# SP queue: schedule of the token-row list prefetches across the attention steps, and the matching fetch counts

A Trainium2 kernel in raw Bass, reviewed for correctness before it was run.

## The reference

~~~python
import numpy as np
import jax
import jax.numpy as jnp
def _softmax(x, axis=-1):
    return jax.nn.softmax(x, axis=axis)
def _gelu(x):
    return jax.nn.gelu(x, approximate=True)
def _silu(x):
    return jax.nn.silu(x)
def _sigmoid(x):
    return jax.nn.sigmoid(x)
def _layernorm(x, axis=-1, eps=1e-05):
    m = jnp.mean(x, axis=axis, keepdims=True)
    v = jnp.var(x, axis=axis, keepdims=True)
    return (x - m) / jnp.sqrt(v + eps)
def _scatter_add(tgt, idx, src, axis=0):
    return tgt.at[idx].add(src)
def _segment_sum(src, seg, n):
    return jax.ops.segment_sum(src, seg, n)
kernel_name = 'mk_seq_preln_d1_jaxref_r8_ceba30'
def setup_inputs(seed: int=0):
    np.random.seed(seed)
    _w = jnp.asarray
    def _L0_attn_setup():
        import jax, jax.numpy as jnp
        import numpy as np
        H = 16
        EPS_DEN = 1e-06
        def _decay_scan(x, decay, init):
            xT = jnp.moveaxis(x, 2, 0)
            def step(s, xt):
                s = decay * s + xt
                return (s, s)
            _, ys = jax.lax.scan(step, init, xT)
            return jnp.moveaxis(ys, 0, 2)
        def _phi(z):
            return jax.nn.elu(z) + 1.0
        def _reference_tuple_inner(x, w_qkv, w_out, decay_param):
            B, T, Hid = x.shape
            D = Hid // H
            qkv = x @ w_qkv
            q, k, v = jnp.split(qkv, 3, axis=-1)
            def to_bhtd(t):
                return t.reshape(B, T, H, D).transpose(0, 2, 1, 3)
            q = _phi(to_bhtd(q))
            k = _phi(to_bhtd(k))
            v = to_bhtd(v)
            decay = jax.nn.sigmoid(decay_param).reshape(1, H, 1)
            init = jnp.zeros((B, H, D), dtype=x.dtype)
            running_kv = _decay_scan(k * v, decay, init)
            running_ksum = _decay_scan(k, decay, init)
            den = jnp.clip(jnp.sum(q * running_ksum, axis=-1, keepdims=True), EPS_DEN, None)
            out = q * running_kv / den
            out = out.transpose(0, 2, 1, 3).reshape(B, T, Hid) @ w_out
            new_kv = running_kv[:, :, -1, :]
            new_ksum = running_ksum[:, :, -1, :]
            return (out, new_kv, new_ksum)
        key = jax.random.key(seed)
        k1, k2, k3 = jax.random.split(key, 3)
        x = jax.random.normal(k1, (2, 512, 256), dtype=jnp.float32)
        w_qkv = jax.random.normal(k2, (256, 768), dtype=jnp.float32) * 0.02
        w_out = jax.random.normal(k3, (256, 256), dtype=jnp.float32) * 0.02
        decay_param = jnp.full((H,), 0.95, dtype=jnp.float32)
        return {'x': x, 'w_qkv': w_qkv, 'w_out': w_out, 'decay_param': decay_param}
    _L0_attn_in = _L0_attn_setup()
    def _L0_ffn_setup():
        import jax, jax.numpy as jnp
        import numpy as np
        B, S, H = (1, 64, 256)
        I = 192
        E = 32
        K = 4
        SCALE = 1.8
        key = jax.random.key(seed)
        ks = jax.random.split(key, 9)
        init = lambda k, shape: jax.random.normal(k, shape, jnp.float32) * (1.0 / np.sqrt(shape[-1]))
        return {'x': jax.random.normal(ks[0], (B, S, H), jnp.float32), 'router_w': init(ks[1], (E, H)), 'router_b': jnp.zeros((E,), jnp.float32), 'gate_w': init(ks[2], (E, I, H)), 'up_w': init(ks[3], (E, I, H)), 'down_w': init(ks[4], (E, H, I)), 'shared_gate_w': init(ks[5], (I, H)), 'shared_up_w': init(ks[6], (I, H)), 'shared_down_w': init(ks[7], (H, I))}
    _L0_ffn_in = _L0_ffn_setup()
    _d = {'L0_attn_x': _L0_attn_in['x'], 'L0_attn_w_qkv': _L0_attn_in['w_qkv'], 'L0_attn_w_out': _L0_attn_in['w_out'], 'L0_attn_decay_param': _L0_attn_in['decay_param'], 'L0_ffn_router_w': _L0_ffn_in['router_w'], 'L0_ffn_router_b': _L0_ffn_in['router_b'], 'L0_ffn_gate_w': _L0_ffn_in['gate_w'], 'L0_ffn_up_w': _L0_ffn_in['up_w'], 'L0_ffn_down_w': _L0_ffn_in['down_w'], 'L0_ffn_shared_gate_w': _L0_ffn_in['shared_gate_w'], 'L0_ffn_shared_up_w': _L0_ffn_in['shared_up_w'], 'L0_ffn_shared_down_w': _L0_ffn_in['shared_down_w']}
    _x0 = _d['L0_attn_x']
    _d['L0_attn_x'] = jax.random.normal(jax.random.fold_in(jax.random.key(seed), 1), (8, 512, 256), dtype=_x0.dtype)
    del _x0
    return _d
def reference(L0_attn_x, L0_attn_w_qkv, L0_attn_w_out, L0_attn_decay_param, L0_ffn_router_w, L0_ffn_router_b, L0_ffn_gate_w, L0_ffn_up_w, L0_ffn_down_w, L0_ffn_shared_gate_w, L0_ffn_shared_up_w, L0_ffn_shared_down_w):
    def _L0_attn_ref(x, w_qkv, w_out, decay_param):
        import jax, jax.numpy as jnp
        import numpy as np
        H = 16
        EPS_DEN = 1e-06
        def _decay_scan(x, decay, init):
            xT = jnp.moveaxis(x, 2, 0)
            def step(s, xt):
                s = decay * s + xt
                return (s, s)
            _, ys = jax.lax.scan(step, init, xT)
            return jnp.moveaxis(ys, 0, 2)
        def _phi(z):
            return jax.nn.elu(z) + 1.0
        def _reference_tuple_inner(x, w_qkv, w_out, decay_param):
            B, T, Hid = x.shape
            D = Hid // H
            qkv = x @ w_qkv
            q, k, v = jnp.split(qkv, 3, axis=-1)
            def to_bhtd(t):
                return t.reshape(B, T, H, D).transpose(0, 2, 1, 3)
            q = _phi(to_bhtd(q))
            k = _phi(to_bhtd(k))
            v = to_bhtd(v)
            decay = jax.nn.sigmoid(decay_param).reshape(1, H, 1)
            init = jnp.zeros((B, H, D), dtype=x.dtype)
            running_kv = _decay_scan(k * v, decay, init)
            running_ksum = _decay_scan(k, decay, init)
            den = jnp.clip(jnp.sum(q * running_ksum, axis=-1, keepdims=True), EPS_DEN, None)
            out = q * running_kv / den
            out = out.transpose(0, 2, 1, 3).reshape(B, T, Hid) @ w_out
            new_kv = running_kv[:, :, -1, :]
            new_ksum = running_ksum[:, :, -1, :]
            return (out, new_kv, new_ksum)
        return _reference_tuple_inner(x, w_qkv, w_out, decay_param)[0]
    def _L0_ffn_ref(x, router_w, router_b, gate_w, up_w, down_w, shared_gate_w, shared_up_w, shared_down_w):
        import jax, jax.numpy as jnp
        import numpy as np
        B, S, H = (1, 64, 256)
        I = 192
        E = 32
        K = 4
        SCALE = 1.8
        b, s, h = x.shape
        xf = x.reshape(-1, h).astype(jnp.float32)
        logits = xf @ router_w.T + router_b
        top_vals, top_idx = jax.lax.top_k(logits, K)
        rw = jax.nn.softmax(top_vals, axis=-1) * SCALE
        combine = jnp.einsum('tke,tk->te', jax.nn.one_hot(top_idx, E, dtype=xf.dtype), rw)
        g = jax.nn.silu(jnp.einsum('th,eih->tei', xf, gate_w))
        u = jnp.einsum('th,eih->tei', xf, up_w)
        routed = jnp.einsum('tei,ehi,te->th', g * u, down_w, combine)
        sg = jax.nn.silu(xf @ shared_gate_w.T)
        su = xf @ shared_up_w.T
        shared = sg * su @ shared_down_w.T
        return (routed + shared).reshape(b, s, h)
    x = L0_attn_x
    x = x + _L0_attn_ref(_layernorm(x, axis=-1), L0_attn_w_qkv, L0_attn_w_out, L0_attn_decay_param)
    x = x + _L0_ffn_ref(_layernorm(x, axis=-1), L0_ffn_router_w, L0_ffn_router_b, L0_ffn_gate_w, L0_ffn_up_w, L0_ffn_down_w, L0_ffn_shared_gate_w, L0_ffn_shared_up_w, L0_ffn_shared_down_w)
    return x
_drawn_inputs = setup_inputs
def setup_inputs(seed=0):
    import zlib
    import numpy as np
    out = dict(_drawn_inputs(seed))
    spreads = {'L0_attn_decay_param': (0.949999988079071, 0.6), 'L0_ffn_router_b': (0.0, 0.1)}
    factors = {'L0_attn_w_qkv': 3.524, 'L0_attn_w_out': 3.43}
    for name, (base, spread) in spreads.items():
        noise = np.random.default_rng([zlib.crc32(name.encode()), seed]).standard_normal(out[name].shape)
        drawn = base * np.exp(spread * noise) if base else spread * noise
        out[name] = jnp.asarray(drawn.astype(out[name].dtype))
    for name, factor in factors.items():
        out[name] = (out[name] * factor).astype(out[name].dtype)
    return out
~~~

## The kernel before

This version passed the check below.

Parts that the change does not touch are left out, as marked.

~~~python
import concourse.bass as bass
from concourse import mybir
from contextlib import ExitStack
def moe_block(nc, x, w_qkv, w_out, decay_param, router_w, router_b, w_early, w_late, out):
    f32, f16, i32, u32 = mybir.dt.float32, mybir.dt.float16, mybir.dt.int32, mybir.dt.uint32
    ALU = mybir.AluOpType
    ACT = mybir.ActivationFunctionType
    AX = mybir.AxisListType
    P = 128
    NB, S, H = x.shape
    T = NB * S
    NT = T // P
    TS = S // P
    HC = H // P
    HEADS = decay_param.shape[0]
    D = H // HEADS
    E = router_w.shape[0]
    I = (w_early.shape[2] - 3 * H + HC * P) // (2 * HC)
    K = 4
    LN_EPS = 1e-5
    DEN_EPS = 1e-6
    IC = I - P
    GU = 2 * I
    GUW = HC * 2 * GU
    DNW = 4 * H
    EW = GUW + DNW
    NE = E + 1
    PREP = 3
    EARLY = PREP * NB
    ROUTED = T * K // P + E - 1
    TILES = NT + ROUTED
    ROUND = 4
    DEEP = 16
    XG = 7
    BATCH = 8
    FEW = 4
    LISTED = (ROUTED + BATCH - 1) // BATCH * BATCH
    CAP = T + P
    ROW = 2 * H + 32
    ID_AT, SHARE_AT, EXP_AT = 2 * H, 2 * H + 8, 2 * H + 16
    SCALE = 1.8
    xv = x.rearrange("b (j p) h -> b p j h", p=P)
    ctx = ExitStack()
    with ctx:
        def sb(name, shape, dt):
            return ctx.enter_context(nc.sbuf_tensor(name, shape, dt))
        def ps(name, shape, dt=f32):
            return ctx.enter_context(nc.psum_tensor(name, shape, dt))
        def sem(name):
            return ctx.enter_context(nc.semaphore(name))
        ACCS = 3
        xrow = nc.dram_tensor("xrow_scratch", [T, ROW // 2], f32, kind="Internal").ap()
        xlist = nc.dram_tensor("xlist_scratch", [E * CAP, ROW // 2], f32, kind="Internal").ap()
        acc = [nc.dram_tensor(f"acc{n}_scratch", [T + P, H], f32, kind="Internal").ap() for n in range(ACCS)]
# ... lines 55 to 58 left out
        pad_block = nc.dram_tensor("pad_scratch", [P, ROW // 2], f32, kind="Internal").ap()
# ... lines 60 to 62 left out
        W = sb("W", [P, NE * EW], f16)
        LATE = (NE - EARLY) * EW // 2
        late = W[:, EARLY * EW:NE * EW].bitcast(f32)
        ARENA = 8448
# ... lines 67 to 105 left out
        STAGES = 2
        PART_AT = [0, GU, 2 * GU, 2 * GU + 2 * H]
        PARTS = len(PART_AT) - 1
# ... lines 109 to 117 left out
        STAGED = PREP * (3 * H + HC * (I + IC))
# ... lines 119 to 126 left out
        aT = [carve(3 * P // 2).bitcast(f16).rearrange("p (n t) -> p n t", n=3) for _ in range(2)]
        sums = [[W[:, 2 * H * TS * (ACCS * b + n):2 * H * TS * (ACCS * b + n + 1)].bitcast(f32).rearrange("p (j h) -> p j h", j=TS)
                 for n in range(ACCS)] for b in range(NB)]
        ident32 = sb("ident32", [P, P], f32)
        ident16 = sb("ident16", [P, P], f16)
        decay_in = sb("decay_in", [HEADS, 1], f32)
        decay = sb("decay", [P, HC], f32)
        rb = sb("rb", [P, E], f32)
        rwT = sb("rwT", [P, HC, 2, E], f16)
        logits = sb("logits", [P, TS, E], f32)
        top8 = sb("top8", [P, TS, 8], f32)
        idx8 = sb("idx8", [P, TS, 8], u32)
        carrier = sb("carrier", [P, 6], f32)
        iota_i = top8[:, :, :].rearrange("p j k -> p (j k)").bitcast(i32)
        iota_e = sb("iota_e", [P, E], f32)
        row = sb("row", [P, 2], f32)
        before = sb("before", [P, P], f16)
        one16 = sb("one16", [P, 1], f16)
        ones16 = one16[:, :].to_broadcast([P, P])
        one = sb("one", [P, 1], f32)
        tiles_i = idx8[:, :, :].rearrange("p j k -> p (j k)").bitcast(i32)
        owner = sb("owner", [P, 2], f32)
        first = sb("first", [P, 2], f32)
        first_row = sb("first_row", [P, 2], f32)
        picks = sb("picks", [P, TS * K * E], f16)
        taken = sb("taken", [P, TS, E], f16)
        paired = logits[:, :, :].rearrange("p j e -> p (j e)").bitcast(f16).rearrange("p (j k e) -> p j k e", j=TS, k=2)
        seen = [sb(f"seen{n}", [P, TS, E], f16) for n in range(2)]
        rank = sb("rank", [P, TS * K], f32)
        dest = sb("dest", [P, K * NT], i32)
        LISTS = 4
        list_row = [sb(f"list_row{n}", [P, ROW // 2], f32) for n in range(LISTS)]
        pad_row = list_row[0][:, :]
        payload = sb("payload", [P, TS * (ROW // 2 - H)], f32)[:, :].rearrange("p (j w) -> p j w", j=TS)
        ids = payload[:, :, 0:1].bitcast(i32)
        shares = payload[:, :, SHARE_AT // 2 - H:SHARE_AT // 2 - H + K]
        row_experts = payload[:, :, EXP_AT // 2 - H:EXP_AT // 2 - H + K]
        share_sum = sb("share_sum", [P, TS], f32)
        mhalf = sb("mhalf", [P, TS], f32)
        eps_words = sb("eps_words", [P, TS], f32)
        stats = [sb(f"stats{n}", [P, TS, 6], f32) for n in range(2)]
        mv = [sb(f"mv{n}", [P, TS, 2], f32) for n in range(2)]
        vare = [sb(f"vare{n}", [P, TS], f32) for n in range(2)]
        rstd = [sb(f"rstd{n}", [P, TS], f32) for n in range(2)]
        headsel = x1_sb[0:HEADS, 1, :]
        ones_row = x1_sb[0:1, 2, 0:P]
        rw_nat = x1_sb[0:E, 0, :]
        rb_row = x1_sb[0:1, 3, 0:E]
        psT = [ps(f"psT{n}", [P, 512]) for n in range(3)]
        psK = ps("psK", [P, S])
        psQ = ps("psQ", [P, S])
        psV = ps("psV", [P, S])
        psD = ps("psD", [P, 2, S])
        psX = [psT[0][:, 0:H].bitcast(f16), psT[1][:, 0:H].bitcast(f16)]
        psG = [psK, psQ]
        psN = [psK, psQ]
        psO = psT[2][:, 3 * P // 2:]
        psA = [bank[:, 0:3 * P // 2].bitcast(f16) for bank in (psV, psT[2])]
        psY = [psD[:, 0, 0:H], psD[:, 1, 0:H]]
        consts_loaded = sem("consts_loaded")
        wqkv_loaded, wqkv_hi, wqkv_lo = sem("wqkv_loaded"), sem("wqkv_hi"), sem("wqkv_lo")
        wout_loaded, wout_scaled = sem("wout_loaded"), sem("wout_scaled")
        x_loaded = [sem(f"x_loaded{n}") for n in range(2)]
        residual_loaded = sem("residual_loaded")
        wstage_loaded = [sem(f"wstage_loaded{q}") for q in range(PREP)]
        minus_made = sem("minus_made")
        x1_stored = sem("x1_stored")
        xrow_stored = sem("xrow_stored")
        setup_pool = sem("setup_pool")
        consts_made = sem("consts_made")
        setup_mm = sem("setup_mm")
        setup_act = sem("setup_act")
        setup_dve = sem("setup_dve")
        ln_stats = [sem(f"ln_stats{n}") for n in range(2)]
        ln_aggr = [sem(f"ln_aggr{n}") for n in range(2)]
        ln_vare = [sem(f"ln_vare{n}") for n in range(2)]
        ln_rstd = [sem(f"ln_rstd{n}") for n in range(2)]
        ln_shift = sem("ln_shift")
        ln_words_made = sem("ln_words_made")
        xn_ready = sem("xn_ready")
        xn_transposed = sem("xn_transposed")
        xnT_hi, xn_less, xnT_ready = sem("xnT_hi"), sem("xn_less"), sem("xnT_ready")
        k_ready, q_ready, v_ready = sem("k_ready"), sem("q_ready"), sem("v_ready")
        k_acted, q_acted = sem("k_acted"), sem("q_acted")
        kphi_done, kv_done, ksum_done = sem("kphi_done"), sem("kv_done"), sem("ksum_done")
        qphi_done, kvsum_done = sem("qphi_done"), sem("kvsum_done")
        qks_done, qks_made, qkv_done = sem("qks_done"), sem("qks_made"), sem("qkv_done")
        den_ready = sem("den_ready")
        den_clipped, den_inverted = sem("den_clipped"), sem("den_inverted")
        rden_spread, rden_turned = sem("rden_spread"), sem("rden_turned")
        attn_done = sem("attn_done")
        proj_ready = sem("proj_ready")
        x1_done = sem("x1_done")
        xn2_ready = sem("xn2_ready")
        hi_done = sem("hi_done")
        split_done = sem("split_done")
        xn2_transposed = sem("xn2_transposed")
        xT2_ready = sem("xT2_ready")
        logits_ready = sem("logits_ready")
        logits_done = sem("logits_done")
        top_done = sem("top_done")
        topi_done = sem("topi_done")
        prep_transposed = sem("prep_transposed")
        prep_hi = sem("prep_hi")
        prep_less = sem("prep_less")
        prep_lo = sem("prep_lo")
        ids_made, route_made = sem("ids_made"), sem("route_made")
        share_shifted, share_exp, share_done = sem("share_shifted"), sem("share_exp"), sem("share_done")
        exps_done, picks_made, taken_done, seen_done = sem("exps_done"), sem("picks_made"), sem("taken_done"), sem("seen_done")
        rank_ready, picks_ranked, rank_done, dest_done = sem("rank_ready"), sem("picks_ranked"), sem("rank_done"), sem("dest_done")
        pay_stored = sem("pay_stored")
        list_loaded = [sem(f"list_loaded{n}") for n in range(LISTS)]
        rows_listed = [sem(f"rows_listed{n}") for n in range(LISTS)]
        dump_stored, zeros_made, zeros_stored = sem("dump_stored"), sem("zeros_made"), sem("zeros_stored")
        chain = sem("chain")
        counts_ready, counts_kept, pads_made, pad_stored, pads_listed = sem("counts_ready"), sem("counts_kept"), sem("pads_made"), sem("pad_stored"), sem("pads_listed")
        owner_done, owner_turned, tables_done = sem("owner_done"), sem("owner_turned"), sem("tables_done")
        late_loaded = [[sem(f"late_loaded{n}_{p}") for p in range(PARTS)] for n in range(STAGES)]
        late_hi, late_lo = sem("late_hi"), sem("late_lo")
        xg_loaded = [sem(f"xg_loaded{c}") for c in range(XG)]
        y_kept = [sem(f"y_kept{c}") for c in range(ROUND)]
        y_stored = [sem(f"y_stored{c}") for c in range(ROUND)]
        x_turned, xT_done, share_picked, token_copied = sem("x_turned"), sem("xT_done"), sem("share_picked"), sem("token_copied")
        gu_ready, silu_done, a_done = sem("gu_ready"), sem("silu_done"), sem("a_done")
        a_hi_done, a_split = sem("a_hi_done"), sem("a_split")
        a_turned, aT_done = sem("a_turned"), sem("aT_done")
        y_ready, y_done = sem("y_ready"), sem("y_done")
        sums_loaded = [sem(f"sums_loaded{b}") for b in range(NB)]
        pairs_added, sums_added, out_stored = sem("pairs_added"), sem("sums_added"), sem("out_stored")
        block = ctx.enter_context(nc.Block())
        def shared_tile(t):
            return 0 <= t < NT
        def routed_tile(t):
            return NT <= t < TILES
        def a_tile(t):
            return 0 <= t < TILES
        def listed(j):
            return rows_listed[j % LISTS], 16 * K * (j // LISTS + 1)
        LIST_FROM = [0, 0, 0] + [14 * n for n in range(NB - 1)]
        NEEDED = [(LIST_FROM[b] + K - 1) // K for b in range(NB + 2)]
        FETCHED = [n + 1 if b >= 3 else 0 for b, n in enumerate(NEEDED)]
        PADDED = [E * max(b - 1, 0) // (NB - 2) for b in range(NB + 1)]
        def y_sent(t):
            if shared_tile(t):
                return y_kept[t % ROUND], 16 * (t // ROUND + 1)
            return y_stored[t % ROUND], 16 * ((t - NT) // ROUND + 1)
        class Step:
            def __init__(self, b):
                self.b = b
                self.past, self.before, self.now, self.after = 2 <= b, 1 <= b <= NB, b < NB, b < NB - 1
        def steps(do):
            for b in range(NB + 1):
                do(Step(b))
        def wait_apart(eng, semaphore, value, place):
            eng.wait_ge(semaphore, value)
            nc.vector.memset(carrier[:, place:place + 1], 0.0)
        BANK_ORDER = [("xn2", 3, -2), ("prep", 7, -1), ("prep", 8, -1), ("prep", 0, 0), ("prep", 1, 0), ("prep", 2, 0), ("prep", 3, 0), ("prep", 4, 0),
                      ("rank", 0, -2), ("prep", 5, 0), ("prep", 6, 0), ("xn2", 0, -1), ("xn2", 1, -1), ("xn2", 2, -1)]
        BANK = {("prep", 0): 2, ("prep", 1): 0, ("prep", 2): 1, ("prep", 3): 2, ("prep", 4): 0, ("prep", 5): 1, ("rank", 0): 2,
                ("xn2", 0): 0, ("xn2", 1): 1, ("xn2", 2): 0, ("xn2", 3): 1, ("prep", 6): 2, ("prep", 7): 0, ("prep", 8): 1}
        def bank_of(kind, n):
            return psT[BANK[kind, n]]
        def rank_bank(b):
            return psV if b < NB - 2 else bank_of("rank", 0)
        def evacuated(kind, n, b):
            if kind == "rank":
                return picks_ranked, b + 1
            if kind == "prep":
                return prep_lo, 9 * b + n + 1
            return xT2_ready, TS * b + n + 1
        def uses_bank(kind, b):
            return (NB - 2 if kind == "rank" else 0) <= b < NB
        def wait_bank(eng, kind, n, b):
            at = [use[0:2] for use in BANK_ORDER].index((kind, n))
            at_step = b - BANK_ORDER[at][2]
            for step_no in range(at_step, at_step - 4, -1):
                for other, m, d in reversed(BANK_ORDER[:at] if step_no == at_step else BANK_ORDER):
                    if uses_bank(other, step_no + d) and BANK[other, m] == BANK[kind, n]:
                        eng.wait_ge(*evacuated(other, m, step_no + d))
                        return
        def load_expert(eng, b, q):
            eng.dma_start(nat[:, q], w_early[PREP * b + q]).then_inc(wstage_loaded[q], 16)
        def staged(b):
            return 16 * (b + 1)
        LATE_N = NE - EARLY
        IN_LAST_PASS = STAGES * PARTS
        def late_part(t):
            k = t - 2 - (t - 2) // 4
            return divmod(IN_LAST_PASS + k, PARTS) if 2 <= t and t % 4 != 1 and IN_LAST_PASS + k < PARTS * LATE_N else None
        WS = 256.0
        QKV_ORDER = (1, 0, 2)
        @block.sync
        def _(sp):
            row_at = [[sp.alloc_register(f"row_at{half}_{n}") for n in range(BATCH)] for half in range(2)]
            row_of = [0] * TILES
            def rows_of(batch):
                sp.load(row_at[batch % 2], row_i[0:1, BATCH * batch:BATCH * (batch + 1)])
                for n, r in enumerate(row_at[batch % 2][0:ROUTED - BATCH * batch]):
                    row_of[NT + BATCH * batch + n] = sp.snap(r, min_val=0, max_val=E * CAP - P)
            def load_late(n, p):
                if n >= STAGES:
                    sp.wait_ge(late_lo, PARTS * (n - STAGES) + p + 1)
                sp.dma_start(stage[n % STAGES][p], w_late[n][:, PART_AT[p]:PART_AT[p + 1]]).then_inc(late_loaded[n % STAGES][p], 16)
            def load_tile(t):
                c = t % XG
                if t >= XG:
                    sp.wait_ge(x_turned, t - XG + 1)
                    if routed_tile(t - XG):
                        sp.wait_ge(share_picked, t - XG - NT + 1)
                if shared_tile(t):
                    sp.dma_start(xg_words[c][:, 0:H], xrow_tiles[t][:, 0:H]).then_inc(xg_loaded[c], 16)
                else:
                    if t == NT:
                        for j in range(NT - LISTS, NT):
                            sp.wait_ge(*listed(j))
                        sp.wait_ge(pads_listed, 16 * E)
                    if (t - NT) % BATCH == 0:
                        rows_of((t - NT) // BATCH)
                    sp.dma_start(xg_words[c], xlist[bass.ds(row_of[t], P)]).then_inc(xg_loaded[c], 16)
            sp.dma_start(x_sb[0], xv[0]).then_inc(x_loaded[0], 16)
            sp.dma_start(wqkv_in, w_qkv.rearrange("(c p) n -> p c n", p=P)).then_inc(wqkv_loaded, 16)
            sp.dma_start(x_sb[1], xv[1]).then_inc(x_loaded[1], 16)
            for q in range(PREP):
                load_expert(sp, 0, q)
            sp.wait_ge(zeros_made, 1)
            for b in range(NB):
                sp.dma_start(acc_v[2][b], row_words).then_inc(zeros_stored, 16)
            sp.dma_start(acc[2][T:T + P], row_words[:, 0]).then_inc(zeros_stored, 16)
            def store_payload(b):
                sp.wait_ge(ids_made, b + 1)
                sp.wait_ge(share_done, b + 1)
                sp.dma_start(xrow_v[b][:, :, H:ROW // 2], payload).then_inc(pay_stored, 16)
            FIRST = XG
            def load_list(j):
                if j >= LISTS:
                    sp.wait_ge(*listed(j - LISTS))
                if j == 0:
                    sp.wait_ge(pad_stored, 16)
                sp.wait_ge(xrow_stored, 16 * (j // TS + 1))
                sp.wait_ge(pay_stored, 16 * (j // TS + 1))
                sp.dma_start(list_row[j % LISTS][:, :], xrow_tiles[j]).then_inc(list_loaded[j % LISTS], 16)
            def step(st):
                b = st.b
                if b >= 3:
                    for j in range(FETCHED[b], NEEDED[b + 1] - 1):
                        load_list(j)
                if 1 <= b < NB:
                    sp.wait_ge(prep_transposed, 9 * b)
                    load_expert(sp, b, 2)
                if st.after:
                    sp.wait_ge(prep_transposed, 9 * b + 3)
                    load_expert(sp, b + 1, 0)
                if b == NB:
                    sp.wait_ge(prep_transposed, 9 * NB)
                    for n in range(STAGES):
                        for p in range(PARTS):
                            load_late(n, p)
                    sp.wait_ge(xn_ready, TS * NB)
                    for t in range(FIRST):
                        load_tile(t)
                if st.before:
                    sp.wait_ge(x1_done, 2 * b)
                    sp.dma_start(x1_v[b - 1], x1_sb).then_inc(x1_stored, 16)
                if b >= 3:
                    load_list(NEEDED[b + 1] - 1)
                if st.after:
                    sp.wait_ge(prep_transposed, 9 * b + 6)
                    load_expert(sp, b + 1, 1)
                if st.before:
                    sp.wait_ge(split_done, 2 * b)
                    sp.dma_start(xrow_v[b - 1][:, :, 0:H], row_words).then_inc(xrow_stored, 16)
                if st.now:
                    if not st.before:
                        sp.wait_ge(setup_mm, 1)
                    else:
                        sp.wait_ge(x1_stored, 16 * b)
                    sp.dma_start(x1_sb, xv[b]).then_inc(residual_loaded, 16)
                if st.past:
                    store_payload(b - 2)
                if b == 1:
                    sp.wait_ge(pads_made, 1)
                    sp.dma_start(pad_block, pad_row).then_inc(pad_stored, 16)
                    sp.wait_ge(pad_stored, 16)
                if 1 <= b < NB - 1:
                    for e in range(PADDED[b], PADDED[b + 1]):
                        sp.dma_start(xlist_e[e, 0:P], pad_block).then_inc(pads_listed, 16)
                if b == 2:
                    load_list(0)
                if b >= 3:
                    load_list(NEEDED[b + 1])
                if b == 0:
                    for n in range(2):
                        sp.dma_start(acc[n][T:T + P], x[0, 0:P]).then_inc(dump_stored, 16)
            steps(step)
            AHEAD = XG - 1
            for t in range(TILES + ROUND):
                if AHEAD <= t + AHEAD < TILES and t + AHEAD >= FIRST:
                    load_tile(t + AHEAD)
                if t < STAGES:
                    for p in range(PARTS):
                        load_late(STAGES + t, p)
                if t == 9:
                    store_payload(NB - 1)
                if t % 5 in (0, 2) and FETCHED[NB + 1] + t // 5 * 2 + t % 5 // 2 < NT:
                    load_list(FETCHED[NB + 1] + t // 5 * 2 + t % 5 // 2)
                if shared_tile(t - 3):
                    sp.wait_ge(y_done, t - 2)
                    sp.dma_start(acc1_tiles[t - 3], y_sb[(t - 3) % ROUND]).then_inc(y_kept[(t - 3) % ROUND], 16)
                if late_part(t - 2) and late_part(t - 2)[0] + STAGES < LATE_N:
                    n, p = late_part(t - 2)
                    load_late(n + STAGES, p)
            for c in range(ROUND):
                sp.wait_ge(*y_sent(TILES - ROUND + c))
            for b in range(NB):
                for n in range(ACCS):
                    sp.dma_start(sums[b][n], acc_v[n][b]).then_inc(sums_loaded[b], 16)
            for b in range(NB):
                sp.wait_ge(sums_added, b + 1)
                sp.dma_start(out_v[b], sums[b][0]).then_inc(out_stored, 16)
            sp.wait_ge(out_stored, 16 * NB)
        def w_halves(e, part):
            off = 2 * part * GU if part < HC else GUW
            width = GU if part < HC else 2 * H
            return W[:, e * EW + off:e * EW + off + width], W[:, e * EW + off + width:e * EW + off + 2 * width], width
        @block.gpsimd
        def _(pool):
            nc.gpsimd.memset(ident32[:, :], 0.0).then_inc(setup_pool, 1)
            nc.gpsimd.memset(row_words, 0.0).then_inc(zeros_made, 1)
            nc.gpsimd.memset(headsel, 0.0).then_inc(setup_pool, 1)
            nc.gpsimd.memset(ones_row, 1.0).then_inc(consts_made, 1)
            nc.gpsimd.memset(mhalf[:, :], -0.5).then_inc(consts_made, 1)
            pool.wait_ge(setup_pool, 2)
            nc.gpsimd.affine_select(out=ident32[:, :], in_=ident32[:, :], compare_op=ALU.not_equal, fill=1.0,
                                    base=0, pattern=[[-1, P]], channel_multiplier=1).then_inc(consts_made, 1)
            hv = headsel.rearrange("p (h d) -> p h d", d=D)
            nc.gpsimd.affine_select(out=hv, in_=hv, compare_op=ALU.not_equal, fill=1.0,
                                    base=0, pattern=[[-1, HEADS], [0, D]], channel_multiplier=1).then_inc(consts_made, 1)
            pool.wait_ge(consts_made, 4)
            nc.gpsimd.tensor_copy(ident16[:, :], ident32[:, :]).then_inc(consts_made, 1)
            nc.gpsimd.iota(iota_i, [[1, E]], base=0, channel_multiplier=0).then_inc(setup_pool, 1)
            nc.gpsimd.iota(tiles_i[:, 0:2], [[P, 2]], base=0, channel_multiplier=1).then_inc(setup_pool, 1)
            nc.gpsimd.memset(before[:, :], 1.0).then_inc(setup_pool, 1)
            nc.gpsimd.memset(payload, 0.0).then_inc(route_made, 1)
            nc.gpsimd.memset(one16[:, :], 1.0).then_inc(route_made, 1)
            nc.gpsimd.memset(one[:, :], 1.0).then_inc(route_made, 1)
            nc.gpsimd.memset(seen[0][:, :, :], 1 / TS).then_inc(route_made, 1)
            pool.wait_ge(setup_pool, 5)
            nc.gpsimd.tensor_copy(iota_e[:, :], iota_i).then_inc(route_made, 1)
            nc.gpsimd.tensor_copy(row[:, :], tiles_i[:, 0:2]).then_inc(route_made, 1)
            nc.gpsimd.affine_select(out=before[:, :], in_=before[:, :], compare_op=ALU.is_ge, fill=0.0,
                                    base=-1, pattern=[[1, P]], channel_multiplier=-1).then_inc(route_made, 1)
            nc.gpsimd.memset(pad_row, 0.0).then_inc(setup_pool, 1)
            pool.wait_ge(setup_pool, 6)
            nc.gpsimd.iota(pad_row[:, ID_AT // 2:ID_AT // 2 + 1].bitcast(i32), [[0, 1]], base=T, channel_multiplier=1).then_inc(pads_made, 1)
            def kv_sum_product(b, c):
                if c == 0:
                    pool.wait_ge(qphi_done, HC * b + HC)
                pool.wait_ge(kvsum_done, HC * b + c + 1)
                nc.gpsimd.tensor_tensor(kvsum[c], qphi[c], kvsum[c], ALU.mult).then_inc(qkv_done, 1)
            def root(n, b):
                pool.wait_ge(ln_vare[n], b + 1)
                if n == 0 and b >= 1:
                    pool.wait_ge(xn_ready, TS * b)
                nc.gpsimd.tensor_tensor(rstd[n][:, :], vare[n][:, :], mhalf[:, :], ALU.pow).then_inc(ln_rstd[n], 1)
            def list_rows(a, z, paced=False):
                for n in range(a, z):
                    j = n // K
                    if paced:
                        pool.wait_ge(x_turned, (n - a) // 2 + 2)
                    if n % K == 0:
                        pool.wait_ge(list_loaded[j % LISTS], 16 * (j // LISTS + 1))
                        pool.wait_ge(dest_done, j // TS + 1)
                    nc.gpsimd.indirect_dma_start(xlist[:, :], bass.IndirectOffsetOnAxis(ap=dest[:, n:n + 1], axis=0),
                                                 list_row[j % LISTS][:, :], None).then_inc(rows_listed[j % LISTS], 16)
            def number_rows(b):
                if b >= 1:
                    pool.wait_ge(pay_stored, 16 * b)
                nc.gpsimd.iota(ids, [[P, TS], [0, 1]], base=P * TS * b, channel_multiplier=1).then_inc(ids_made, 1)
            def step(st):
                b = st.b
                def list_some(a, z):
                    if b >= 2:
                        list_rows(min(LIST_FROM[b] + a, LIST_FROM[b + 1]), min(LIST_FROM[b] + z, LIST_FROM[b + 1]))
                if b >= 3:
                    list_some(0, 1)
                if st.after:
                    root(0, b + 1)
                if b >= 3:
                    list_some(1, 7)
                if st.past:
                    number_rows(b - 2)
                if st.before:
                    root(1, b - 1)
                if b >= 3:
                    list_some(7, 20)
                if st.now:
                    kv_sum_product(b, 0)
                    kv_sum_product(b, 1)
            root(0, 0)
            steps(step)
            number_rows(NB - 1)
            list_rows(LIST_FROM[NB + 1], K * NT, paced=True)
            pool.wait_ge(x1_stored, 16 * NB)
            pool.wait_ge(dump_stored, 16 * 2)
            pool.wait_ge(zeros_stored, 16 * (NB + 1))
            for t in range(NT - ROUND, NT):
                pool.wait_ge(*y_sent(t))
            for t in range(NT, TILES):
                pool.wait_ge(token_copied, t - NT + 1)
                pool.wait_ge(y_done, t + 1)
                if t - ACCS >= NT:
                    pool.wait_ge(*y_sent(t - ACCS))
                nc.gpsimd.indirect_dma_start(acc[t % ACCS][:, :], bass.IndirectOffsetOnAxis(ap=token[:, (t - NT) % DEEP:(t - NT) % DEEP + 1], axis=0),
                                             y_sb[t % ROUND], None, compute_op=ALU.add).then_inc(y_stored[t % ROUND], 16)
        @block.scalar
        def _(act):
            act.dma_start(decay_in[:, :], decay_param.rearrange("(h o) -> h o", o=1)).then_inc(consts_loaded, 16)
            act.dma_start(rb_row, router_b.rearrange("(o e) -> o e", o=1)).then_inc(consts_loaded, 16)
            act.dma_start(rw_nat, router_w).then_inc(consts_loaded, 16)
            act.dma_start(wout_sb, w_out.rearrange("(c p) n -> p c n", p=P)).then_inc(wout_loaded, 16)
            def norm_in(b):
                act.wait_ge(ln_shift, b + 1)
                if b >= 1:
                    act.wait_ge(xn_transposed, HC * b)
                for j in range(TS):
                    nc.scalar.activation(xn[:, j], x_sb[b % 2][:, j], ACT.Identity, bias=shift[:, j:j + 1], scale=rstd[0][:, j:j + 1]).then_inc(xn_ready, 1)
            act.wait_ge(wqkv_loaded, 16)
            for which in QKV_ORDER:
                cols = slice(which * H, (which + 1) * H)
                nc.scalar.activation(wqkv[:, 0, :, cols], wqkv_in[:, :, cols], ACT.Copy, scale=WS).then_inc(wqkv_hi, 1)
# ... lines 557 to 565 left out
            def act_tile(t):
# ... lines 567 to 580 left out
                if a_tile(t - 2):
# ... lines 582 to 586 left out
                    if routed_tile(t - 2):
                        act.wait_ge(share_picked, t - 2 - NT + 1)
                        nc.scalar.activation(y_sb[(t - 2) % ROUND], psY[t % 2], ACT.Copy, scale=share[:, (t - 2 - NT) % DEEP:(t - 2 - NT) % DEEP + 1]).then_inc(y_done, 1)
                    else:
                        nc.scalar.activation(y_sb[(t - 2) % ROUND], psY[t % 2], ACT.Copy, scale=1 / WS).then_inc(y_done, 1)
                if late_part(t):
# ... lines 593 to 647 left out
            def step(st):
# ... lines 649 to 686 left out
                if st.before:
                    if b == 1:
                        act.wait_ge(zeros_stored, 16 * (NB + 1))
                    else:
                        act.wait_ge(xrow_stored, 16 * (b - 1))
                    rows_hi(b - 1, 0)
# ... lines 693 to 714 left out
        def _(dve):
# ... lines 716 to 736 left out
            norm_shift(0)
            for n, which in enumerate(QKV_ORDER):
                cols = slice(which * H, (which + 1) * H)
                dve.wait_ge(wqkv_hi, n + 1)
# ... lines 741 to 1018 left out
        def _(pe):
# ... lines 1020 to 1042 left out
            def prep_in(b, n):
# ... lines 1044 to 1047 left out
                if part < HC:
                    for m in range(3):
                        last = nc.tensor.matmul(bank[:, m * P:(m + 1) * P], gu_nat[:, q, m, part * P:(part + 1) * P], ident32[:, :],
                                                start=(m == 0), stop=(m == 2), is_transpose=True)
                else:
                    for c in range(HC):
                        nc.tensor.matmul(bank[:, c * P:(c + 1) * P], dn_nat[:, q, c, 0:P], ident32[:, :],
# ... lines 1055 to 1063 left out
            def rank_rows(b):
                pe.wait_ge(taken_done, b + 1)
                if b < NB - 2:
                    pe.wait_ge(kv_done, HC * (b + 2) + 1)
                else:
                    wait_bank(pe, "rank", 0, b)
                out_all = rank_bank(b)[:, 0:TS * E]
# ... lines 1071 to 1073 left out
                if b == 0:
                    pe.wait_ge(route_made, 7)
                else:
                    pe.wait_ge(seen_done, b)
                for j in range(TS):
# ... lines 1079 to 1086 left out
            def turn_owners():
                pe.wait_ge(owner_done, 1)
                for n in range(2):
                    width = min(P, LISTED - n * P)
                    nc.tensor.matmul(psO[:, n * P:n * P + width], owner[:, n:n + 1].to_broadcast([P, P]), ident32[:, 0:width], start=True, stop=True)
                    last = nc.tensor.transpose(psO[0:1, LISTED + n * P:LISTED + n * P + width], first_row[0:width, n:n + 1] if width < P else first_row[:, n:n + 1], ident32[0:width, 0:width])
                last.then_inc(owner_turned, 1)
            def turn_in(t):
# ... lines 1095 to 1100 left out
            def experts_of(batch):
                pe.load(expert_at[batch % 2], owner_i[0:1, FEW * batch:FEW * (batch + 1)])
                for n, r in enumerate(expert_at[batch % 2][0:ROUTED - FEW * batch]):
                    at_of[NT + FEW * batch + n] = pe.snap(r, min_val=0, max_val=(E - 1) * EW)
            def weights(t, off, width, height=P):
# ... lines 1106 to 1108 left out
            def pe_tile(t):
# ... lines 1110 to 1145 left out
                if a_tile(t - 2):
                    u = t % 2
                    pe.wait_ge(aT_done, t - 1)
                    parts = ((0, 0, P), (1, 1, P), (2, 0, P), (0, 2, P), (1, 3, P))
                    for n, (part, q, height) in enumerate(parts):
                        last = nc.tensor.matmul(psY[u], aT[u][0:height, part], weights(t - 2, GUW + q * H, H, height), start=(n == 0), stop=(n == len(parts) - 1))
                    last.then_inc(y_ready, 1)
# ... lines 1153 to 1319 left out
_INS = ['L0_attn_x', 'L0_attn_w_qkv', 'L0_attn_w_out', 'L0_attn_decay_param', 'L0_ffn_router_w', 'L0_ffn_router_b',
        'L0_ffn_gate_w', 'L0_ffn_up_w', 'L0_ffn_down_w', 'L0_ffn_shared_gate_w', 'L0_ffn_shared_up_w', 'L0_ffn_shared_down_w']
_OUTS = [((8, 512, 256), 'float32')]
# ... lines 1323 to 1334 left out
def kernel(**inputs):
# ... lines 1336 to 1344 left out
    for name in _INS[:6] + ['w_early', 'w_late']:
        a = _np.ascontiguousarray(given[name])
        arrays[f"in_{name}_dram"] = a
        args.append(nc.dram_tensor(f"in_{name}_dram", a.shape, _mybir.dt.from_np(a.dtype), kind="ExternalInput").ap())
    for i, (shape, dtype) in enumerate(_OUTS):
        dt = _mybir.dt.from_np(_np.dtype(dtype))
        args.append(nc.dram_tensor(f"out_{i}_dram", shape, dt, kind="ExternalOutput").ap())
# ... lines 1352 to 1356 left out
~~~

## The change

The SP queue feeds the four `list_row` buffers that Pool scatters into `xlist`. The change issues each step's final list fetch together with the one before it, right after the `x1` store, so the rows are in SBUF before Pool begins the next step's scatters. In the last step, the freed place at the end fetches one list further ahead. `FETCHED` is rewritten so that the tile loop resumes at the correct list.

~~~diff
--- before.py
+++ after.py
@@ -263,9 +263,9 @@
         def listed(j):
             return rows_listed[j % LISTS], 16 * K * (j // LISTS + 1)
         LIST_FROM = [0, 0, 0] + [14 * n for n in range(NB - 1)]
         NEEDED = [(LIST_FROM[b] + K - 1) // K for b in range(NB + 2)]
-        FETCHED = [n + 1 if b >= 3 else 0 for b, n in enumerate(NEEDED)]
+        FETCHED = [0, 0, 0] + [n + 1 for n in NEEDED[3:NB + 1]] + [NEEDED[NB + 1] + 2]
         PADDED = [E * max(b - 1, 0) // (NB - 2) for b in range(NB + 1)]
         def y_sent(t):
             if shared_tile(t):
                 return y_kept[t % ROUND], 16 * (t // ROUND + 1)
@@ -387,9 +387,10 @@
                 if st.before:
                     sp.wait_ge(x1_done, 2 * b)
                     sp.dma_start(x1_v[b - 1], x1_sb).then_inc(x1_stored, 16)
                 if b >= 3:
-                    load_list(NEEDED[b + 1] - 1)
+                    for j in range(NEEDED[b + 1] - 1, NEEDED[b + 1] + 1):
+                        load_list(j)
                 if st.after:
                     sp.wait_ge(prep_transposed, 9 * b + 6)
                     load_expert(sp, b + 1, 1)
                 if st.before:
@@ -411,10 +412,10 @@
                     for e in range(PADDED[b], PADDED[b + 1]):
                         sp.dma_start(xlist_e[e, 0:P], pad_block).then_inc(pads_listed, 16)
                 if b == 2:
                     load_list(0)
-                if b >= 3:
-                    load_list(NEEDED[b + 1])
+                if b == NB:
+                    load_list(NEEDED[b + 1] + 1)
                 if b == 0:
                     for n in range(2):
                         sp.dma_start(acc[n][T:T + P], x[0, 0:P]).then_inc(dump_stored, 16)
             steps(step)
~~~

## The check

The check is the build for the chip, then a run in the instruction-level simulator with its race detector on. The run must end, and the outputs must be finite and agree with the reference within bounds. The ways it can end:

A. it passes
B. a data race: two accesses to the same memory (SBUF, PSUM or DRAM) that nothing orders, a PSUM bank conflict among them
C. a semaphore race: a wait that different increments can meet, or an increment or clear that is not ordered with a wait and can change what the wait sees
D. deadlock or hang: instructions wait on each other for ever, whether the build finds the cycle, the simulator stops, or the run times out
E. NaN or inf turns up in an output or on the way
F. wrong values: finite, but they differ from the reference by more than the check allows
G. a read of memory that was never written or still holds another tile's data, or an access out of bounds
H. the build refuses the kernel: no space, an operand or instruction that the hardware rules do not allow, or a check of the builder such as low-precision accumulation
I. the chip stops the program with an error

## The review, before the run

The constants are NB = 8, TS = 4, K = 4, LISTS = 4, NT = 32.
- `LIST_FROM` = 0,0,0,0,14,28,42,56,70,84.
- `NEEDED` = 0,0,0,0,4,7,11,14,18,21.
- `FETCHED` was 0,0,0,1,5,8,12,15,19,22. It is now the same except that the last entry is 23.

**Coverage of lists.** Step 2 loads list 0. Step 3 loads 1, 2, then 3, 4. Step 4 loads 5, then 6, 7. Step 8 loads 19, then 20, 21, then 22. The tile loop starts at 23 and reaches 31 at t = 20. Each list is fetched once and in order, so the `list_loaded` counts remain right.

**Order of SP's own waits (the risk).** `load_list(j)` contains `sp.wait_ge(xrow_stored, 16 * (j // TS + 1))` and `sp.wait_ge(pay_stored, 16 * (j // TS + 1))`. In the code shown, both semaphores are raised only by DMAs that SP itself issues. `pay_stored` comes from `store_payload(b - 2)`, which stands near the end of step b, after the moved fetch. When SP reaches the new loop in step b, it has issued payloads 0 to b-3. `pay_stored` can therefore be at most 16·(b-2), and the largest list that can pass is 4(b-2)-1 = 4b-9.

Comparing that limit with the largest list now fetched there, `NEEDED[b+1]`:
- b = 3: limit 3, fetches 4. It does not fit.
- b = 4: limit 7, fetches 7.
- b = 5: limit 11, fetches 11.
- b = 6: limit 15, fetches 14.
- b = 7: limit 19, fetches 18.
- b = 8: limit 23, fetches 21.

In step 3, `load_list(4)` needs `pay_stored` ≥ 32. Only `store_payload(0)`, issued in step 2, has been sent, so the semaphore stands at 16. The second increment comes from `store_payload(1)`, which sits behind this wait in SP's program order. SP waits for a DMA that only SP can issue later.

The old code fetched list 4 at the end of step 3, after `store_payload(1)`, where the same wait was met. `xrow_stored` is not the blocker, because steps 1 and 2 have already sent 32.

Nothing shown breaks the wait. Pool's `number_rows` and the producers of `share_done` only prepare the payload and do not store it. With SP stopped, the expert load for step 4, the `xrow` store of block 2 and the next residual load are never issued, so the other engines run dry too.

**Slot reuse.** `load_list(j)` also waits on `listed(j - LISTS)`.
- List 4 waits for rows 0 to 3. Pool lists them in step 3 from lists already loaded, so this wait passes before the fatal one.
- List 7 in step 4 waits for rows up to 15. Pool reaches row 15 in `list_some(1, 7)`.
- Lists 11, 14, 18 and 21 wait for rows 31, 43, 59 and 71, which are also in that group of their own step.

No buffer is overwritten early.

**Tile loop.** List 24 is fetched at t = 2 and needs `pay_stored` 112, which step 8 supplies. List 28 is now fetched at t = 12 and needs 128, which `store_payload(NB - 1)` at t = 9 supplies. List 25 at t = 5 needs rows to 87, paced by `x_turned` ≥ 3, and `load_tile` runs six tiles ahead. This part is safe.

**Other classes.** No operand, shape, dtype, PSUM bank or engine instruction changes. List loads retain their `list_loaded`, `rows_listed`, `xrow_stored` and `pay_stored` guards, so no race, stale read or numeric change appears. The build has nothing new to refuse.

**Least trusted place:** the two-list loop after the `x1` store, on its first trip at b = 3.

Chances: A 3%, B 1%, C 1%, D 93%, E 0.5%, F 0.5%, G 0.5%, H 0.3%, I 0.2%.

Forecast: D.

## The result

The version deadlocked.

~~~text
DeadlockException: Deadlock detected!
simulate(): machine quiescent with 7 timeline(s) still parked — deadlock:
  core 0 I-10363: parked on SemWait { wait: SyncWait { sync_type: semaphore, id: 110, ant_name: Some("wstage_loaded1"), wait_mode: sem_ge_imm, wait_value: Some(80), wait_reg: None }, receive_overhead_ns: 12 }
  core 0 I-138: parked on SemWait { wait: SyncWait { sync_type: semaphore, id: 182, ant_name: Some("pay_stored"), wait_mode: sem_ge_imm, wait_value: Some(32), wait_reg: None }, receive_overhead_ns: 0 }
  core 0 I-2142: parked on SemWait { wait: SyncWait { sync_type: semaphore, id: 183, ant_name: Some("list_loaded0"), wait_mode: sem_ge_imm, wait_value: Some(32), wait_reg: None }, receive_overhead_ns: 8 }
  core 0 I-3963: parked on SemWait { wait: SyncWait { sync_type: semaphore, id: 128, ant_name: Some("ln_shift"), wait_mode: sem_ge_imm, wait_value: Some(6), wait_reg: None }, receive_overhead_ns: 4 }
  core 0 I-6895: parked on SemWait { wait: SyncWait { sync_type: semaphore, id: 182, ant_name: Some("pay_stored"), wait_mode: sem_ge_imm, wait_value: Some(32), wait_reg: None }, receive_overhead_ns: 7 }
  core 0 I-6897: parked on DeviceAcquire { device: Engine { engine: DVE, component: WAIT_STAGE }, role: OTHER, parts: DeviceParts { mask: 65535, mode: 0 } }
  core 0 I-6899: parked on DeviceAcquire { device: Engine { engine: DVE, component: WAIT_STAGE }, role: OTHER, parts: DeviceParts { mask: 65535, mode: 0 } }
  Core 0: SP waits for an instruction of its own.
  Core 0: SP is stuck at I-138 (DMACopy, kernel.py:367): pay_stored (Sem182) is 16 and must be >= 32. SP I-147 (DMACopy, kernel.py:358) would add 16, but comes 5 instructions after this wait, on the same engine; 6 more instructions would add to it.
  Core 0: PL is stuck at I-2142 (EventSemaphore, just before kernel.py:500): list_loaded0 (Sem183) is 16 and must be >= 32. SP I-138 (DMACopy, kernel.py:367) would add 16, but SP is stuck at it; 6 more instructions would add to it.
  Core 0: DVE is stuck at I-6895 (TensorTensor, kernel.py:895): pay_stored (Sem182) is 16 and must be >= 32. SP I-147 (DMACopy, kernel.py:358) would add 16, but comes 5 instructions after I-138, where SP is stuck; 6 more instructions would add to it.
  Core 0: PE is stuck at I-10363 (EventSemaphore, just before kernel.py:1051): wstage_loaded1 (Sem110) is 64 and must be >= 80. SP I-140 (DMACopy, kernel.py:308) would add 16, but comes 1 instruction after I-138, where SP is stuck; 3 more instructions would add to it.
[cut]
~~~

## The repair

A later version passed the same check. Against the failing version:

~~~diff
--- before.py
+++ after.py
@@ -382,19 +382,19 @@
                         for p in range(PARTS):
                             load_late(n, p)
                     sp.wait_ge(xn_ready, TS * NB)
                     for t in range(FIRST):
                         load_tile(t)
                 if st.before:
                     sp.wait_ge(x1_done, 2 * b)
                     sp.dma_start(x1_v[b - 1], x1_sb).then_inc(x1_stored, 16)
                 if b >= 3:
-                    for j in range(NEEDED[b + 1] - 1, NEEDED[b + 1] + 1):
+                    for j in range(NEEDED[b + 1] - 1, min(NEEDED[b + 1] + 1, TS * (b - 2))):
                         load_list(j)
                 if st.after:
                     sp.wait_ge(prep_transposed, 9 * b + 6)
                     load_expert(sp, b + 1, 1)
                 if st.before:
                     sp.wait_ge(split_done, 2 * b)
                     sp.dma_start(xrow_v[b - 1][:, :, 0:H], row_words).then_inc(xrow_stored, 16)
                 if st.now:
                     if not st.before:
@@ -407,18 +407,20 @@
                 if b == 1:
                     sp.wait_ge(pads_made, 1)
                     sp.dma_start(pad_block, pad_row).then_inc(pad_stored, 16)
                     sp.wait_ge(pad_stored, 16)
                 if 1 <= b < NB - 1:
                     for e in range(PADDED[b], PADDED[b + 1]):
                         sp.dma_start(xlist_e[e, 0:P], pad_block).then_inc(pads_listed, 16)
                 if b == 2:
                     load_list(0)
+                if b == 3:
+                    load_list(NEEDED[b + 1])
                 if b == NB:
                     load_list(NEEDED[b + 1] + 1)
                 if b == 0:
                     for n in range(2):
                         sp.dma_start(acc[n][T:T + P], x[0, 0:P]).then_inc(dump_stored, 16)
             steps(step)
             AHEAD = XG - 1
             for t in range(TILES + ROUND):
                 if AHEAD <= t + AHEAD < TILES and t + AHEAD >= FIRST:
~~~

## Which parts matter

Each of these was run through the same check:

- only the part of the repair at lines 391 to 391 (from `for j in range(NEEDED[b + 1] - 1, NEEDED[b + 1] + 1):`) of the failing version: deadlocked, as before
- only the part of the repair at lines 416 to 416 (from `if b == NB:`) of the failing version: deadlocked, as before

## Why

**The fault.** The failing version moves the fetch of list `NEEDED[b + 1]` from the end of a step to just after the `x1` store:

`for j in range(NEEDED[b + 1] - 1, NEEDED[b + 1] + 1):`

`load_list(j)` contains `sp.wait_ge(pay_stored, 16 * (j // TS + 1))`. In the lines shown, `pay_stored` is raised only by `store_payload`, which SP itself issues. During the steps that call is `store_payload(b - 2)`, and it stands later in the step than the new loop.

**The count.** At the loop in step b, SP has issued payloads 0 to b-3, so `pay_stored` can reach 16·(b-2) and list 4b-9 is the last that can pass.
- In step 3 the limit is list 3. `NEEDED[4]` is 4, so the loop calls `load_list(3)` and then `load_list(4)`.
- List 4 needs 16·(4 // 4 + 1) = 32, but only `store_payload(0)` has been issued, so the semaphore stays at 16.
- In steps 4 to 8 this loop fetches lists 7, 11, 14, 18 and 21 at most, against limits of 7, 11, 15, 19 and 23. Only step 3 breaks.

**The message.** SP is stuck at I-138: "pay_stored (Sem182) is 16 and must be >= 32". In SP's order I-138 comes first. I-147, which would add the missing 16, "comes 5 instructions after this wait, on the same engine". So the earlier SP instruction waits for a later one that SP cannot reach.

The other engines wait on SP:
- Pool waits for `list_loaded0` at 32. By count that is row 16, the first row of list 4, reached in Pool's step 4. I-138 would supply it.
- DVE waits for `pay_stored` at 32, which I-147 would supply.
- PE waits for `wstage_loaded1` at 80, which is `staged(4)`. I-140, one instruction after I-138, would supply it.
- One more timeline is parked on `ln_shift` at 6. That matches `norm_in(5)` on the scalar engine, which waits for DVE's shift.

**The repair.** It has two parts.
- `min(NEEDED[b + 1] + 1, TS * (b - 2))` limits the loop to lists whose payload store is already issued. The bound bites only in step 3: 4 against 5. In steps 4 to 8 it is 8, 12, 16, 20 and 24 against 8, 12, 15, 19 and 22.
- `if b == 3:` with `load_list(NEEDED[b + 1])` fetches list 4 near the end of step 3, after `store_payload(1)`, where the version before the change fetched it.

Both parts are needed, as the runs of each alone show: each "deadlocked, as before".
- With the second part alone, the early `load_list(4)` is still there and blocks first.
- With the cap alone, nothing fetches list 4. Step 4 resumes at `FETCHED[4]` = 5. By count, Pool then stops at row 16 for `list_loaded[0]` ≥ 32. SP then stops in step 4 as well, at `store_payload(2)` at the latest: it waits for `ids_made` ≥ 3, and Pool's `number_rows(2)` stands behind row 16. The next load of that slot, list 8 in step 5, is not reached.

This cures the fault. The guard on `pay_stored` stays, and the fetch moves to a place where it can be met.

**Not involved.** The new `FETCHED` and the `if b == NB:` fetch of list 22 are unchanged in the version that passed.

**Not settled.** The messages of the two part runs are not printed, so the stall point given for the cap alone is a count. The list also ends in "[cut]". Moving the whole fetch back to the end of the step is not run together with the new `FETCHED`.

## On a chip

The kernel would most likely hang on a chip too, because SP would hold at the wait in front of the DMA and never reach the later store that satisfies it. The Trainium skill's "DMA: Bandwidth & Descriptors" says a DMA's semaphore wait happens on the issuing sequencer before dispatch, and "Debugging Trainium Hangs" lists unsatisfiable semaphore waits as a cause of kernel hangs. No chip run is shown.

## The review in hindsight

The review was right, and the tool named the same wait with the same numbers. The deciding step was to ask who raises `pay_stored`, find that it is SP itself, and compare its position in SP's program with the moved fetch. The resulting bound, "the largest list that can pass is 4(b-2)-1 = 4b-9", was then checked for every step instead of one. Only b = 3 failed: "`load_list(4)` needs `pay_stored` ≥ 32", with the semaphore at 16.

A check of a typical middle step would have passed. Steps 4 and 5 fit exactly, at 7 against 7 and 11 against 11, and the later ones have room.

The review also separated the guards. It showed that `xrow_stored` already had 32 and that the slot wait `listed(0)` would pass, which left `pay_stored` as the only blocker. Its forecast that the expert load for step 4 would never be issued agrees with PE's wait on `wstage_loaded1`. No real flaw was found in it.

## What to carry to other kernels

When an issue is moved earlier in an engine's program, list every wait that travels with it, and check for each whether the instruction that meets it is on the same engine and now comes later. Work the bound out for every trip, the first included: here one step of six failed and two fitted exactly. When a repair removes an item from one place in a hand-kept schedule, check that some other place still issues it, because the cap alone also deadlocked.
